# A change to a kernel

A Trainium2 kernel in raw Bass. Each change is traced through the code before it is run; then its result is given, and at the end why.

## The inputs

From the reference program:

~~~python
kernel_name = 'mk_macaron_d1_jaxref_r4_9a4957'
~~~

The reference program's inputs, by name, type and shape:

~~~text
L0_attn_x: float32 [4, 1024, 256]
L0_attn_ln_w: float32 [256]
L0_attn_ln_b: float32 [256]
L0_attn_W_in: float32 [256, 1120]
L0_attn_conv_w: float32 [4, 1, 544]
L0_attn_conv_b: float32 [544]
L0_attn_A_log: float32 [64]
L0_attn_Dp: float32 [64]
L0_attn_dt_bias: float32 [64]
L0_attn_rms_w: float32 [512]
L0_attn_W_out: float32 [512, 256]
L0_ffn_router_w: float32 [8, 256]
L0_ffn_w1: float32 [8, 256, 512]
L0_ffn_w2: float32 [8, 512, 256]
~~~

## The kernel

This version passes the check below. Parts that the changes do not touch are left out, as marked.

~~~python
import math
from contextlib import ExitStack
import concourse.bass as bass
from concourse import mybir
F32, F16, U8 = mybir.dt.float32, mybir.dt.float16, mybir.dt.uint8
U32, I32 = mybir.dt.uint32, mybir.dt.int32
ALU = mybir.AluOpType
ACT = mybir.ActivationFunctionType
AX = mybir.AxisListType
ds = bass.ds
P = 128
B, T, D = 4, 1024, 256
E, HID = 8, 512
QT = P // B
NT = B * T // P
KD, KH = D // P, HID // P
HT = NT // 2
UNIT = 64
CAP = UNIT * P
NS = 48
WSCALE = 64.0
WN = E * KD * HID
# ... lines 23 to 25 left out
DI, DS_, DC, NH = 512, 16, 4, 64
HP = DI // NH
NB = DI // P
C_ID, C_HALF, C_QM, C_IOTA, C_ECAP, C_TAB, C_OCT, C_TOK, C_PAD, C_UNIT = range(10)
GT_, NG = 4, 8
HG = NG // 2
PACK = 8
PHASES = (((4, 24), (6, 8), (8, 39)), ((3, 16), (5, 16), (6, 8), (8, 31)))
OLD = (4, 5)
TILES = (2 * NT * P + E * (P - 1)) // P
LT = -(-TILES // PACK) * PACK
# ... lines 37 to 49 left out
def settled(r):
    i = [groups for groups, _ in PHASES[r]].index(OLD[r]) + 1
    left = 2 * OLD[r] * GT_ + E - 1 - first_tile(r, i)
    for _, n in PHASES[r][i:-1]:
# ... lines 54 to 66 stand in the diff
A_LOG_MAX = 88.0
LOG1P = ((0.4144192636013031, -0.962152361869812, 0.0742628201842308),
         (0.45970457792282104, -0.6549577116966248, 0.5710303783416748),
         (0.5534895062446594, -0.04552553594112396, 0.9979274272918701),
         (0.6860160827636719, 0.692435622215271, 0.5205329060554504))
C_W = [P, P, QT, E, E, NS, NS, 2 * (NT + 1), LT, E + 1]
C_OFF = [sum(C_W[:i]) for i in range(len(C_W) + 1)]
V_LNW, V_LNB, V_CW, V_CB, V_RMS, V_DTB, V_DP, V_AL = range(8)
# ... lines 75 to 78 left out
def slot_of(r, s):
    return r * LT + s
# ... lines 81 to 86 left out
def takes(r, s):
    return sum(1 for m in TILE_AT if m % NTAKE == 0 and m <= slot_of(r, s))
# ... lines 89 to 92 left out
    def link(self, ins):
        self.n += 1
        ins.then_inc(self.sem, 1)
        self.eng.wait_ge(self.sem, self.n)
def build(nc, a, out):
    with ExitStack() as ctx:
        def sb(name, shape, dt=F32):
            return ctx.enter_context(nc.sbuf_tensor(name, shape, dt))
        def sem(name):
            return ctx.enter_context(nc.semaphore(name))
        banks = [ctx.enter_context(nc.psum_tensor(f"bank{i}", [P, 512], F32)) for i in range(6)]
# ... lines 104 to 106 left out
        weights = sb("weights", [P, 4 * 2 * WN], U8)
        halves = [weights[:, i * 2 * WN:(i + 1) * 2 * WN].bitcast(F16) for i in range(4)]
        w1, w2 = dict(zip("hl", halves[0:2])), dict(zip("hl", halves[2:4]))
        X = sb("X", [P, NT * D])
        rw = sb("rw", [P, KD * E])
        cst = sb("cst", [P, C_OFF[-1]])
        cst16 = sb("cst16", [P, 6 * P], F16)
        def const(i, n=None):
            return cst[:, C_OFF[i]:C_OFF[i] + (n or C_W[i])]
        ident = const(C_ID)
        ident16, before16, ones16, upto16, past16, chunk16 = (cst16[:, i * P:(i + 1) * P] for i in range(6))
        mv = sb("mv", [P, 2 * NT])
# ... lines 119 to 125 stand in the diff
        lake = sb("lake", [P, LAKE])
        used = [0]
        def carve(cols, dt=F32, rows=P, of=arena):
            n = cols * (1 if dt != F16 else 0) or cols // 2
            at, used[0] = used[0], used[0] + n
            assert used[0] <= (ARENA if of is arena else LAKE), used[0]
            v = of[0:rows, at:at + n]
            return v if dt == F32 else v.bitcast(dt)
# ... lines 134 to 137 left out
        drow32 = [carve(GT_ * ROW // 2, of=lake) for p in range(2)]
        xT = [carve(2 * 2 * D, F16, of=lake) for p in range(2)]
        drow32 += [carve(GT_ * ROW // 2, of=lake) for p in range(2)]
        drow = [t.bitcast(F16) for t in drow32]
# ... lines 142 to 145 left out
        ixf = sb("ixf", [P, 2 * GT_])
# ... lines 147 to 149 left out
        ed = [sb(f"ed{p}", [P, GT_]) for p in range(2)]
        den = sb("den", [P, GT_])
        rk = sb("rk", [P, GT_ * E])
        prod = sb("prod", [P, 2 * GT_ * E])
        counted = [sb(f"counted{p}", [P, E]) for p in range(2)]
# ... lines 155 to 163 stand in the diff
        ntf = sb("ntf", [P, 2 * E])
        avail = sb("avail", [P, 2 * E])
        cum = sb("cum", [P, 2 * E])
# ... lines 167 to 173 left out
        tabe = sb("tabe", [P, LT])
        tabi = sb("tabi", [1, LT // 2], I32)
        octf = sb("octf", [1, NS + NS // PACK])
# ... lines 177 to 184 stand in the diff
        hl = [carve(HID, F16) for p in range(HB)]
        ysb = [carve(D) for p in range(YB)]
        experts_end = used[0]
# ... lines 188 to 195 stand in the diff
        bd = carve(NH * B * HP)
        GT = carve(DI)
        xo = [carve(D), sb("xo", [P, D])]
        used[0] = experts_end
        diagD = carve(DI)
        upto = carve(QT * P, F16)
# ... lines 202 to 245 left out
        def S(name):
            if name not in s:
                s[name] = sem(name)
            return s[name]
        def hold(eng, name):
            eng.sem_inc(S(f"held_{name}"), 1)
        def until(routing, label):
            for at in routing:
                if at == label:
# ... lines 255 to 262 stand in the diff
        ov = out.rearrange("b (k t) d -> k b t d", t=QT)
        NCHUNK = E
# ... lines 265 to 287 left out
        def weight_part(k):
            n, j = k // 2, k % 2
            w, at = (w1, w2)[n // NCHUNK], (n % NCHUNK) * 1024 + j * 512
            return n, w["h"][:, at:at + 512], w["l"][:, at:at + 512], stage[n % NSTAGE][:, j * 512:(j + 1) * 512]
        def split_high(act, k):
            n, hi, lo, raw = weight_part(k)
            act.wait_ge(S(f"stage_in{n % NSTAGE}"), 16 * (n // NSTAGE + 1))
            act.activation(hi, raw, ACT.Copy, scale=WSCALE).then_inc(S("high_done"), 1)
# ... lines 296 to 302 left out
        def route_dve(dve, r, chain):
            g0 = r * NG
            if r == 0:
# ... lines 306 to 308 left out
                dve.scalar_tensor_tensor(out=by_half[:, :, 1], in0=rw[:, :].rearrange("p (c e) -> p c e", e=E), scalar=WSCALE,
                                         in1=by_half[:, :, 0], op0=ALU.mult, op1=ALU.subtract).then_inc(S("rw_low"), 1)
            def start_count():
                dve.tensor_copy(counted[0][:, :], const(C_ECAP)).then_inc(S("counted"), 1)
            def stats(g):
# ... lines 314 to 324 left out
                dve.tensor_scalar(row(var, g, GT_), v, EPS, None, ALU.add).then_inc(S("var"), 1)
            def norm(g):
                dve.wait_ge(S("rstd"), g0 + g + 1)
# ... lines 328 to 334 left out
            def low(g):
                d = drow[g % HG].rearrange("p (j c) -> p j c", c=ROW)
                for h in range(2):
                    q = 2 * g0 + pair(g, h)
                    dve.wait_ge(S("hi"), q + 1)
                    dve.tensor_tensor(d[:, 2 * h:2 * h + 2, D:2 * D], xh[q % 4].rearrange("p (j c) -> p j c", c=D),
                                      d[:, 2 * h:2 * h + 2, 0:D], ALU.subtract).then_inc(S("lo"), 1)
            oh4 = oh[:, :].rearrange("p (j two e) -> p j two e", two=2, e=E)
            rk4 = rk[:, :].rearrange("p (j e) -> p j e", e=E)
            pr4 = prod[:, :].rearrange("p (j two e) -> p j two e", two=2, e=E)
            def choose(g):
                dve.wait_ge(S("logit_ps"), 2 * g0 + pair(g, 1) + 1)
# ... lines 347 to 352 left out
                dve.tensor_tensor(dm[g % 2][:, :], top[:, :, 1], top[:, :, 0], ALU.subtract).then_inc(S("dm"), 1)
# ... lines 354 to 357 left out
                chain.link(dve.tensor_tensor(oh[:, :].rearrange("p (c e) -> p c e", e=E),
                                          const(C_IOTA).unsqueeze(1).to_broadcast([P, 2 * GT_, E]),
                                          ixf[:, :].unsqueeze(2).to_broadcast([P, 2 * GT_, E]), ALU.is_equal))
                chain.link(dve.tensor_tensor(ohb[g % 2][:, :].rearrange("p (j e) -> p j e", e=E), oh4[:, :, 0], oh4[:, :, 1],
                                          ALU.add))
# ... lines 363 to 368 stand in the diff
                                          counted[p][:, :].unsqueeze(1).to_broadcast([P, GT_, E]), ALU.add))
# ... lines 370 to 390 stand in the diff
                two = groups > OLD[r]
                cols, j = -(-n // PACK) * PACK, 2 * E if two else E
                dve.wait_ge(S("counted"), r * (NG + 1) + groups + 1)
                chain.link(dve.tensor_tensor(cnt[:, 0:E], counted[groups % 2][:, :], const(C_ECAP), ALU.subtract))
                if last:
                    dve.tensor_copy(padi[:, :], counted[0][0:1, :]).then_inc(S("pad"), 1)
# ... lines 397 to 458 left out
            if r:
                dve.wait_ge(S("m_intra"), NT)
            norm(0)
            low(0)
            for g in range(NG):
# ... lines 464 to 476 left out
                if r == 0 and g == HG:
                    for k in range(2 * NCHUNK, 2 * NCHUNK + 6):
                        split_low(dve, k)
                if g + 1 < NG:
                    low(g + 1)
# ... lines 482 to 489 stand in the diff
                        split_low(dve, k)
                if r == 0 and g == HG:
# ... lines 492 to 494 left out
                    for late in range(HG + 2, NG):
                        stats(late)
                    yield ("stats", NG - 1)
# ... lines 498 to 504 stand in the diff
            if r == 0:
                act.wait_ge(S("const_in"), 48)
                by_half = rwf[:, :].rearrange("p (c two e) -> p c two e", two=2, e=E)
                act.activation(by_half[:, :, 0], rw[:, :].rearrange("p (c e) -> p c e", e=E), ACT.Copy, scale=WSCALE)\
                    .then_inc(S("rw_high"), 1)
            def turned_rows(g):
                for h in range(2):
# ... lines 512 to 515 left out
                    act.activation(xT[h][:, :], banks[h][:, :].bitcast(F16), ACT.Copy).then_inc(S("xt"), 1)
            def rows(g):
                d = drow[g % HG].rearrange("p (j c) -> p j c", c=ROW)
                if g0 + g >= HG:
                    act.wait_ge(S(f"scat_{g % HG}"), 16 * 2 * GT_ * ((g0 + g) // HG))
# ... lines 521 to 528 left out
            def ratio(g):
                act.wait_ge(S("dm"), g0 + g + 1)
                act.activation(ed[g % 2][:, :], dm[g % 2][:, :], ACT.Exp, scale=1.0 / WSCALE).then_inc(S("ed"), 1)
# ... lines 532 to 552 left out
        def route_pe(pe, r):
            g0 = r * NG
# ... lines 555 to 557 left out
            def turned_rows(g):
                for h in range(2):
# ... lines 560 to 563 left out
                    to = banks[h][:, :].bitcast(F16)
                    for x in range(2):
                        for c in range(2 * KD):
                            at = (2 * h + x) * ROW + c * P
# ... lines 568 to 570 left out
            def logits(g):
                for h in range(2):
                    q = 2 * g0 + pair(g, h)
                    pe.wait_ge(S("xt"), q + 1)
                    if g0 + g:
                        pe.wait_ge(S("ohb"), g0 + g)
# ... lines 577 to 583 left out
            def ranks(g):
                pe.wait_ge(S("ohb"), g0 + g + 1)
                if g0 + g:
                    pe.wait_ge(S("slot"), g0 + g)
                o, to = ohb[g % 2], rank_ps
# ... lines 589 to 597 left out
            for g in range(NG):
                ranks(g)
                yield ("ranks", g)
                if g == 0 and r:
                    pe.wait_ge(S("m_GT"), NT)
                    pe.wait_ge(S("m_x"), NT)
# ... lines 604 to 608 left out
        def route_pool(pool, r):
            g0 = r * NG
# ... lines 611 to 613 left out
            def power_of(g):
                pool.wait_ge(S("var"), g0 + g + 1)
                hold(pool, "pool")
                pool.tensor_tensor(row(rstd, g, GT_), row(var, g, GT_), row(mhalf, g, GT_), ALU.pow).then_inc(S("rstd"), 1)
            def spare():
                hold(pool, "pool")
                for i in range(SPARE):
                    pool.dma_start(disp[E * CAP + i * P:E * CAP + (i + 1) * P, :], zrow[:, :]).then_inc(S("spare"), 16)
            power_of(0)
            power_of(1)
            yield ("power", 1)
            if r == 0:
                pool.memset(zrow[:, :], 0.0).then_inc(S("zrow_set"), 1)
# ... lines 627 to 633 stand in the diff
                if g + 2 < (NG if r else HG + 2):
                    power_of(g + 2)
                    yield ("power", g + 2)
                pool.wait_ge(S("slot"), g0 + g + 1)
                pool.wait_ge(S("lo"), 2 * g0 + pair(g, 1) + 1)
                pool.wait_ge(S("tok"), g0 + g + 1)
                hold(pool, "pool")
# ... lines 641 to 647 stand in the diff
                        power_of(late)
                    yield ("power", NG - 1)
        def pads(eng, r, experts):
            eng.wait_ge(S("zrow_set"), 2)
            eng.wait_ge(S("pad"), r + 1)
            for e in experts:
                at = eng.value_load(padi[0:1, e:e + 1], min_val=0, max_val=(E - 1) * CAP + NT * P)
                eng.dma_start(disp[ds(at, P), :], zrow[:, :]).then_inc(S("padded"), 16)
        def sent(eng, r, groups):
            for j in range(HG):
                uses = len(range(j, r * NG + groups, HG))
                if uses:
                    eng.wait_ge(S(f"scat_{j}"), 16 * 2 * GT_ * uses)
        def padded(eng, r):
            eng.wait_ge(S("padded"), 16 * E * (r + 1))
            eng.wait_ge(S("spare"), 16 * SPARE)
        COMBINE_AT, LOAD_AT, STORE_AT = 53, 57, 58
        EARLY = TILES - COMBINE_AT
# ... lines 666 to 673 left out
        def pool_tail(r, s):
            return s >= last_first(r) + XIN
        def rows_in(r, s):
            m = slot_of(r, s)
            return sum(16 if pool_tail(*TILE_AT[j]) else 32 for j in TILE_AT if j <= m and j % XIN == m % XIN)
        def tails_in(r, s):
# ... lines 680 to 686 stand in the diff
                i = phase_of(r, s)
                if s == first_tile(r, i):
                    if s == last_first(r):
                        pads(sp, r, range(0, E, 2))
                    sp.wait_ge(S("table"), phase_no(r, i) + 1)
                at = first_row(sp, words, r, s)
# ... lines 693 to 698 left out
                was = before(XIN, r, s)
                if was:
# ... lines 701 to 710 stand in the diff
                    if s == LOAD_AT:
                        all_stored(sp, number(r, settled(r)))
                    n = TILES - LOAD_AT
                    for k in range((s - LOAD_AT) * EARLY // n, (s - LOAD_AT + 1) * EARLY // n):
# ... lines 715 to 721 left out
        def experts_store(pool, r, routing, turns=()):
            until(routing, ("sent", 3, 2 * GT_ - 1) if r else ("power", NG - 1))
            words = {}
            for s in range(TILES):
                n = number(r, s)
                if s + XIN < TILES and pool_tail(r, s + XIN):
                    if s == last_first(r):
                        pool.wait_ge(S("table"), phase_no(r, len(PHASES[r]) - 1) + 1)
                        padded(pool, r)
                        sent(pool, r, NG)
                    at = first_row(pool, words, r, s + XIN)
# ... lines 733 to 739 stand in the diff
                hold(pool, "pool")
                place = slot_of(r, s) % NIDX
                pool.indirect_dma_start(ychosen, bass.IndirectOffsetOnAxis(ap=didx[:, place:place + 1], axis=0),
                                        ysb[n % YB][:, :], None).then_inc(S(f"yst_{n % YB}"), 16)
# ... lines 744 to 752 left out
        def experts_pe(pe, r, routing, turns=()):
            until(routing, ("logits", 4) if r else ("turned", 5))
            words = {}
# ... lines 756 to 774 left out
            def up(s):
                n, at = number(r, s), slot_of(r, s) % XIN
                pe.wait_ge(S(f"xin_{at}"), rows_in(r, s))
# ... lines 778 to 790 left out
            def down(s):
                n = number(r, s)
                pe.wait_ge(S("hl"), n + 1)
                if n >= 2:
                    pe.wait_ge(S("ysb"), n - 1)
# ... lines 796 to 815 left out
        def down_ps(n):
            return banks[4 + n % 2][:, 0:D]
        ACT_AT = ({1: ("rows", 6), 2: ("ratio", 5), 4: ("turned", 6), 8: ("rows", 7), 9: ("ratio", 6), 11: ("turned", 7),
                   14: ("ratio", 7)},
# ... lines 820 to 826 stand in the diff
            def relu(s):
                n = number(r, s)
# ... lines 829 to 833 left out
                act.activation(hr[n % 2][:, :], up_ps(n)[:, :], ACT.Relu, scale=1.0 / WSCALE).then_inc(S("hr"), 1)
# ... lines 835 to 838 left out
            def yout(s):
                n = number(r, s)
# ... lines 841 to 847 stand in the diff
                if s >= 2:
                    yout(s - 2)
                if s in ACT_AT[r]:
                    until(routing, ACT_AT[r][s])
                if s in ACT_TURNS and r == 0:
# ... lines 853 to 866 left out
        def experts_dve(dve, r, routing, chain, turns=()):
            def take(s0):
                w = min(NTAKE, TILES - s0)
                if pool_tail(r, s0):
                    dve.wait_ge(S(f"tail_in{slot_of(r, s0) // NTAKE % 2}"), tails_in(r, s0))
                for s in range(s0, s0 + w):
                    if not pool_tail(r, s):
                        dve.wait_ge(S(f"xin_{slot_of(r, s) % XIN}"), rows_in(r, s))
                    was = before(NIDX, r, s)
                    if was:
# ... lines 877 to 888 stand in the diff
                if n >= 2:
                    dve.wait_ge(S("hl"), n - 1)
                dve.tensor_tensor(hq[n % 2][:, :], hr[n % 2][:, :], hr[n % 2][:, :], ALU.mult).then_inc(S("hq"), 1)
# ... lines 892 to 895 left out
                dve.tensor_tensor(hl[n % HB][:, :], hq[n % 2][:, :], hh[n % HB][:, :], ALU.subtract).then_inc(S("hl"), 1)
            until(routing, ("place", 3) if r else ("split",))
            for s in range(TILES):
                low(number(r, s))
                if s % NTAKE == 1:
                    take(s - 1)
                if s in DVE_AT[r]:
                    until(routing, DVE_AT[r][s])
                if s in DVE_TURNS and r == 0:
# ... lines 905 to 934 stand in the diff
            for b in range(B):
                act.dma_start(out[b].rearrange("(k t) d -> t k d", t=QT)[:, g * n:(g + 1) * n, :],
                              X[b * QT:(b + 1) * QT, g * n * D:(g + 1) * n * D].rearrange("t (k d) -> t k d", d=D))\
# ... lines 938 to 956 left out
        def after(eng, name, count):
            if count > 0:
                eng.wait_ge(S(name), count)
        def inside(k):
            return 0 <= k < NT
# ... lines 962 to 969 left out
        def mamba_dve(dve, routing, chain):
# ... lines 971 to 976 left out
            for n in range(3):
# ... lines 978 to 981 left out
                dve.tensor_tensor(rest_of_bias[:, :], rest_of_bias[:, :], part, ALU.subtract).then_inc(S("m_one"), 1)
# ... lines 983 to 991 left out
            dve.tensor_scalar(negA[:, :], negA[:, :], -1.0, None, ALU.mult).then_inc(S("m_negA"), 1)
            dve.wait_ge(S("m_negA"), 1)
            def stats(k):
                dve.wait_ge(S("m_xsum"), 32 * (k + 1))
# ... lines 996 to 999 left out
                dve.tensor_scalar(ma[:, 9:10], ma[:, 7:8], 1.0 + EPS, EPS * EPS, ALU.mult, ALU.add).then_inc(S("m_va"), 1)
            def norm(k):
                dve.wait_ge(S("m_ra"), k + 1)
                after(dve, "m_xm", k)
                dve.tensor_scalar(xn[:, :], Xk(k), ma[:, 6:7], ma[:, 11:12], ALU.subtract, ALU.mult).then_inc(S("m_xn"), 1)
                dve.tensor_scalar(ma[:, 12:13], ma[:, 10:11], 1.0, None, ALU.add).then_inc(S("m_shift"), 1)
                dve.scalar_tensor_tensor(out=ma[:, 13:14], in0=ma[:, 6:7], scalar=-1.0, in1=ma[:, 10:11],
                                         op0=ALU.mult, op1=ALU.mult).then_inc(S("m_shift"), 1)
            def steps(k):
# ... lines 1009 to 1017 left out
                dve.tensor_scalar(a_[:, :], a_[:, :], CLAMP * DOWN, ASCALE / DOWN, ALU.max, ALU.mult).then_inc(S("m_log"), 1)
            def rest_of_log(k):
# ... lines 1020 to 1022 left out
                dve.tensor_tensor(a16[p][:, NH:2 * NH], a_[:, :], a16[p][:, 0:NH], ALU.subtract).then_inc(S("m_a"), 1)
            def conv(k):
# ... lines 1025 to 1027 left out
                for c in range(DC - 1):
                    for j in range(NB + 1):
# ... lines 1030 to 1032 left out
                        dve.scalar_tensor_tensor(out=o, in0=taps(p, c, QT)[:, j], scalar=vc(V_CW, j * DC + c, 1), in1=o,
                                                 op0=ALU.mult, op1=ALU.add).then_inc(S("m_tap"), 1)
# ... lines 1035 to 1055 left out
            def gate_in(k):
                dve.wait_ge(S("m_tz"), k + 1)
                dve.scalar_tensor_tensor(out=gz[k % 2][:, :], in0=tz[:, :], scalar=1.0, in1=banks[3][:, :],
                                         op0=ALU.add, op1=ALU.mult).then_inc(S("m_gz"), 1)
# ... lines 1060 to 1083 left out
            def gate(k):
# ... lines 1085 to 1087 left out
                dve.tensor_tensor(G[:, :], yi[p][:, :], gz[p][:, :], ALU.mult).then_inc(S("m_G"), 1)
# ... lines 1089 to 1130 left out
        def mamba_pool(pool, routing):
# ... lines 1132 to 1146 left out
            def add_out(k):
                pool.wait_ge(S("m_x"), k + 1)
                pool.wait_ge(S("m_xm"), k + 1)
                pool.dma_start(Xk(k), xo[k % 2][:, :], accum_op=ALU.add).then_inc(S("m_xout"), 16)
            def add_carried(k):
                pool.wait_ge(S("m_yd"), k + 1)
                pool.wait_ge(S("m_yi"), k + 1)
                pool.dma_start(yi[k % 2][:, :], yc[:, :], accum_op=ALU.add).then_inc(S("m_car"), 16)
            def add_state(k):
                pool.wait_ge(S("m_hn"), k + 1)
                pool.wait_ge(S("m_Hd"), k + 1)
                pool.dma_start(Hs[:, :], hn[:, :], accum_op=ALU.add).then_inc(S("m_state"), 16)
            def add_turned(k):
                p = k % 2
                pool.wait_ge(S("m_yw"), 64 * (k + 1))
# ... lines 1162 to 1170 stand in the diff
                if inside(i + 3):
                    add_choice(i + 3, 0)
                    yield ("choice", i + 3, 0)
# ... lines 1174 to 1189 left out
                    add_turned(i)
                if i == NT:
                    until(routing, ("sent", 0, 2 * GT_ - 1))
# ... lines 1193 to 1201 stand in the diff
                sp.wait_ge(S("m_dtx"), k + 1)
                after(sp, "m_intra", k)
                for b in range(B):
                    sp.dma_start(bd[b * QT:(b + 1) * QT, b * DI:(b + 1) * DI], dtx[k % 2][b * QT:(b + 1) * QT, :])\
                        .then_inc(S("m_bd"), 16)
            def move(k):
# ... lines 1208 to 1211 left out
                for j in range(4):
                    sp.dma_start(whole.rearrange("(b t) (j c) -> j t b c", b=B, j=4)[j],
                                 y1[j * QT:(j + 1) * QT, :].rearrange("t (b c) -> t b c", b=B)).then_inc(S("m_yw"), 16)
            yield from mamba_load(sp)
# ... lines 1216 to 1230 stand in the diff
            act.wait_ge(S("m_in"), 16 * 6)
            act.wait_ge(S("m_alog"), 2)
            act.activation(negA[:, :], negA[:, :], ACT.Exp).then_inc(S("m_expA"), 1)
            act.wait_ge(S("table"), len(PHASES[0]))
# ... lines 1235 to 1246 stand in the diff
                act.activation(ee[:, :], sums_ps, ACT.Exp, scale=1.0 / ASCALE).then_inc(S("m_ee"), 1)
            def decays(k, g):
# ... lines 1249 to 1256 left out
            def turned_gate(k):
                act.wait_ge(S("m_GTp"), k + 1)
                after(act, "m_o", k)
                act.activation(GT[:, :], banks[1][:, :], ACT.Copy).then_inc(S("m_GT"), 1)
            def gate_in(k):
# ... lines 1262 to 1264 left out
                act.activation(tz[:, :], banks[3][:, :], ACT.Tanh, scale=0.5).then_inc(S("m_tz"), 1)
            def shifted(k):
                act.wait_ge(S("m_shift"), 2 * (k + 1))
                act.activation(Xk(k), Xk(k), ACT.Identity, scale=ma[:, 12:13], bias=ma[:, 13:14]).then_inc(S("m_xm"), 1)
            def normed(k):
                act.wait_ge(S("m_xT"), k + 1)
                after(act, "m_z", k - 1)
                for c in range(KD):
                    m = act.activation(xnT[k % 2][:, c * P:(c + 1) * P], banks[0][:, c * P:(c + 1) * P], ACT.Identity,
                                       scale=vc(V_LNW, c, 1), bias=vc(V_LNB, c, 1))
                m.then_inc(S("m_xnT"), 1)
            def out_of_heads(k):
                after(act, "m_yw", 64 * k)
                act.wait_ge(S("m_intra"), k + 1)
                act.activation(y1[:, :].rearrange("t (b r e) -> t r b e", b=B, e=HP),
                               banks[6][:, :].rearrange("t (r b e) -> t r b e", b=B, e=HP), ACT.Copy).then_inc(S("m_y1"), 1)
            def tanh_conv(k):
# ... lines 1282 to 1285 left out
                act.activation(th[:, :], cv[k % 2][:, :], ACT.Tanh, scale=0.5).then_inc(S("m_th"), 1)
            def steps(k):
# ... lines 1288 to 1290 left out
                act.activation(v_[:, :], v_ps, ACT.Copy).then_inc(S("m_v"), 1)
                act.wait_ge(S("m_abs"), 2 * k + 1)
                act.activation(e_[:, :], vabs[:, :], ACT.Exp, scale=-1.0).then_inc(S("m_abs"), 1)
            def factors(k):
# ... lines 1295 to 1304 left out
            def channels_bc(k):
# ... lines 1306 to 1310 left out
                act.activation(taps(p, DC - 1, QT)[:, NB], banks[2][:, 0:P].rearrange("p (b t) -> p b t", t=QT),
                               ACT.Copy).then_inc(S("m_Ub"), 1)
            def channels(k):
# ... lines 1314 to 1317 left out
                for j in range(NB):
                    act.activation(cv[p][:, j * P:(j + 1) * P], banks[1][:, j * P:(j + 1) * P], ACT.Identity,
                                   scale=vc(V_CW, j * DC + DC - 1, 1), bias=vc(V_CB, j, 1))
                act.activation(taps(p, DC - 1, QT)[:, 0:NB], banks[1][:, :].rearrange("p (j b t) -> p j b t", b=B, t=QT),
                               ACT.Copy).then_inc(S("m_U"), 1)
            def high_log(k):
                act.wait_ge(S("m_log"), k + 1)
                after(act, "m_Lp", 4 * (k - 1))
                act.activation(a16[k % 2][:, 0:NH], a_[:, :], ACT.Copy).then_inc(S("m_high"), 1)
            def spread_c(k):
                act.wait_ge(S("m_g"), k + 1)
                after(act, "m_inter", k - 1)
                act.activation(cm[k % 2][:, :], bc[k % 2][B * DS_:, :], ACT.Copy).then_inc(S("m_cm"), 1)
            def finish(k):
# ... lines 1332 to 1334 left out
                act.activation(xo[k % 2][:, :], banks[5][:, 0:D], ACT.Identity, scale=mss[:, 2:3]).then_inc(S("m_x"), 1)
            def skipped(k):
                act.wait_ge(S("m_xdp"), k + 1)
                after(act, "m_G", k - 1)
                act.activation(yi[k % 2][:, :], banks[3][:, :], ACT.Copy).then_inc(S("m_yd"), 1)
            def state(k):
                act.wait_ge(S("m_sp"), k + 1)
                after(act, "m_state", 16 * k)
                act.activation(hn[:, :], banks[7][:, 0:DI // 2], ACT.Copy).then_inc(S("m_hn"), 1)
            def turned_b(k):
                act.wait_ge(S("m_cbp"), k + 1)
                act.wait_ge(S("m_cb"), k + 1)
                act.activation(bt[k % 2][:, :], bt_ps, ACT.Copy).then_inc(S("m_bt"), 1)
            for i in range(FIRST, LAST):
                if inside(i):
# ... lines 1350 to 1358 stand in the diff
                    decays(i, 3)
                if inside(i - 1):
# ... lines 1361 to 1397 left out
        def mamba_pe(pe, routing):
# ... lines 1399 to 1533 left out
            pe.wait_ge(S("m_upto"), 16)
# ... lines 1535 to 1610 left out
def constants():
# ... lines 1612 to 1614 left out
    same = p // QT == q // QT
    parts = {
        C_ID: p == q,
        C_HALF: np.where(p < B * DS_, 0.25, 0.5) * (p % (B * DS_) // DS_ == q // QT),
        C_QM: p % QT <= np.arange(QT)[None, :],
        C_IOTA: np.broadcast_to(np.arange(E)[None, :], (P, E)),
# ... lines 1621 to 1627 stand in the diff
    }
    c32 = np.concatenate([np.asarray(parts[i], np.float32) for i in range(len(C_W))], axis=1)
    c16 = np.concatenate([p == q, p < q, np.ones((P, P), bool), same & (p <= q), same & (p > q),
                          p // QT == q % (B * DS_) // DS_], axis=1).astype(np.float16)
    s_, t = np.arange(P)[None, None, :], np.arange(QT)[None, :, None]
    r_ = np.arange(P)[:, None, None]
    upto = (r_ // QT == s_ // QT) & (r_ > s_) & (r_ % QT <= t)
    return np.ascontiguousarray(c32), c16, upto.reshape(P, QT * P).astype(np.float16)
def kernel(**inputs):
# ... lines 1637 to 1640 left out
    c32, c16, upto = constants()
# ... lines 1642 to 1664 left out
~~~

## The check

Each version is built for the chip and then run in the instruction-level simulator with its race detector on. The run must end, and the outputs must be finite and agree with the reference within bounds. A version can fail by a data race, a semaphore race, a deadlock, NaN or inf, wrong values, a read of memory that it has not written, or a refusal by the build. The simulator fills memory that was never written with NaN and refuses most reads of bytes that still belong to an earlier tile.

## Change 1, to the kernel above

~~~diff
--- before.py
+++ after.py
@@ -54,13 +54,14 @@
         left -= min(max(left - E, 0), n)
     return last_first(r) + left
 XIN, YB, HB = 8, 3, 3
-ROW = 2 * D + 6
+TAIL = 5
+ROW = 2 * D + 2 * TAIL
 SPARE = TILES - 2 * NT
 NTAKE = 4
 NIDX, NYL = 20, 8
 NSTAGE = 8
 XTH_FREE = 2 * (NSTAGE + 3)
-ARENA, LAKE = 8984, 8952
+ARENA, LAKE = 9000, 8952
 CLAMP = -110.0
 DOWN = 2.0 ** -20
 ASCALE = 128.0
@@ -119,7 +120,7 @@
         var = sb("var", [P, NT])
         rstd = sb("rstd", [P, NT])
         mhalf = sb("mhalf", [P, NT])
-        disp = nc.dram_tensor("disp", (E * CAP + SPARE * P, ROW), F16, kind="Internal").ap()
+        disp = nc.dram_tensor("disp", (E * CAP + SPARE * P, ROW // 2), F32, kind="Internal").ap()
         turned_y = nc.dram_tensor("turned_y", (2 * P, DI), F32, kind="Internal").ap()
         ychosen = nc.dram_tensor("ychosen", (2 * NT * P + 2 * P * LT, D), F32, kind="Internal").ap()
         arena = sb("arena", [P, ARENA])
@@ -155,9 +156,9 @@
         slotf = sb("slotf", [P, 2 * GT_])
         sloti = [sb(f"sloti{p}", [P, 2 * GT_], U32) for p in range(4)]
         didx = sb("didx", [P, NIDX], U32)
-        place = [sb(f"place{p}", [P, 3 * NTAKE]) for p in range(2)]
-        wts = sb("wts", [P, 2 * NT])
-        zrow = sb("zrow", [P, ROW], F16)
+        place = [sb(f"place{p}", [P, 4 * NTAKE]) for p in range(2)]
+        share = sb("share", [P, NIDX])
+        zrow = sb("zrow", [P, ROW // 2])
         cnt = sb("cnt", [P, 2 * E])
         padi = sb("padi", [1, E], I32)
         nti = sb("nti", [P, 2 * E], I32)
@@ -177,8 +178,8 @@
         octi = sb("octi", [1, LT // PACK], I32)
         used[0] = 0
         xTh = [carve(4 * P, F16) for p in range(XIN)]
-        tails = carve(XIN * 3)
-        xtail = [tails[:, p * 3:(p + 1) * 3].bitcast(F16) for p in range(XIN)]
+        tails = carve(XIN * TAIL)
+        xtail = [tails[:, p * TAIL:(p + 1) * TAIL] for p in range(XIN)]
         hr = [carve(HID) for p in range(2)]
         hq = [carve(HID) for p in range(2)]
         hh = [carve(HID, F16) for p in range(HB)]
@@ -188,8 +189,8 @@
         used[0] = 0
         stage = [carve(1024) for p in range(NSTAGE)]
         used[0] = 0
-        yl = [carve(2 * D, of=lake) for p in range(NYL)]
-        yg = [sb(f"yg{p}", [P, 2 * D]) for p in range(2)]
+        yls = carve(NYL * 2 * D, of=lake)
+        yl = [yls[:, p * 2 * D:(p + 1) * 2 * D] for p in range(NYL)]
         st = sb("st", [P, 6 * GT_])
         used[0] = 0
         R = carve(NH * QT)
@@ -255,8 +256,6 @@
                     return
         def Xk(k):
             return X[:, ds(k * D, D)] if not isinstance(k, int) else X[:, k * D:(k + 1) * D]
-        def tail(t):
-            return t[:, 2 * D:ROW].bitcast(F32)
         def row(t, k, n):
             return t[:, ds(k * n, n)]
         xv = a["x"].rearrange("b (k t) d -> k b t d", t=QT)
@@ -363,6 +362,9 @@
                 dve.sem_inc(S("ohb"), 1)
             def place_rows(g):
                 p, ranks = g % 2, rank_ps
+                words = drow32[g % HG].rearrange("p (j c) -> p j c", c=ROW // 2)
+                dve.wait_ge(S("ed"), g0 + g + 1)
+                dve.tensor_scalar(den[:, :], ed[p][:, :], 1.0, 2.0 * WSCALE, ALU.add, ALU.mult)
                 dve.wait_ge(S("rank_ps"), g0 + g + 1)
                 dve.wait_ge(S("counted"), r * (NG + 1) + g + 1)
                 chain.link(dve.tensor_tensor(rk4, ranks[:, 0:GT_ * E].rearrange("p (j e) -> p j e", e=E),
@@ -370,21 +372,14 @@
                 dve.tensor_tensor(counted[1 - p][:, :], counted[p][:, :], ranks[:, GT_ * E:(GT_ + 1) * E], ALU.add)\
                     .then_inc(S("counted"), 1)
                 for x in range(2):
-                    m = dve.tensor_tensor(pr4[:, :, x], oh4[:, :, x], rk4, ALU.mult)
-                chain.link(m)
-                chain.link(dve.tensor_reduce(slotf[:, :], prod[:, :].rearrange("p (c e) -> p c e", e=E), AX.X, ALU.add))
+                    dve.tensor_tensor(pr4[:, :, x], oh4[:, :, x], rk4, ALU.mult)
                 if g0 + g >= HG:
                     dve.wait_ge(S(f"scat_{g % HG}"), 16 * 2 * GT_ * ((g0 + g) // HG))
-                first = drow32[g % HG].rearrange("p (j c) -> p j c", c=ROW // 2)[:, :, D + 2]
-                chain.link(dve.tensor_copy(first, ixf[:, :].rearrange("p (j two) -> p j two", two=2)[:, :, 0]))
+                chain.link(dve.reciprocal(words[:, :, D + 3], den[:, :]))
+                dve.tensor_tensor(words[:, :, D + 4], words[:, :, D + 3], ed[p][:, :], ALU.mult)
+                dve.tensor_copy(words[:, :, D + 2], ixf[:, :].rearrange("p (j two) -> p j two", two=2)[:, :, 0])
+                chain.link(dve.tensor_reduce(slotf[:, :], prod[:, :].rearrange("p (c e) -> p c e", e=E), AX.X, ALU.add))
                 dve.tensor_copy(sloti[g % HG][:, :], slotf[:, :]).then_inc(S("slot"), 1)
-            def weights_of(g):
-                p = g % 2
-                dve.wait_ge(S("ed"), g0 + g + 1)
-                wt = wts[:, :].rearrange("p (k two) -> p k two", two=2)[:, g * GT_:(g + 1) * GT_]
-                chain.link(dve.tensor_scalar(den[:, :], ed[p][:, :], 1.0, 2.0 * WSCALE, ALU.add, ALU.mult))
-                chain.link(dve.reciprocal(wt[:, :, 0], den[:, :]))
-                dve.tensor_tensor(wt[:, :, 1], wt[:, :, 0], ed[p][:, :], ALU.mult).then_inc(S("wts"), 1)
             def table(i):
                 groups, n = PHASES[r][i]
                 last, at = groups == NG, first_tile(r, i)
@@ -482,8 +477,6 @@
                     yield ("low", g + 1)
                 if not ahead:
                     place_rows(g)
-                if g:
-                    weights_of(g - 1)
                 yield ("place", g)
                 if r == 0 and g < HG:
                     for k in range(g * 4, g * 4 + 4):
@@ -498,7 +491,6 @@
                 for i, (groups, _) in enumerate(PHASES[r]):
                     if groups == g + 1:
                         yield from table(i)
-            weights_of(NG - 1)
         logit_ps, rank_ps = banks[2][:, 0:GT_ * 2 * E], banks[3][:, 0:(GT_ + 1) * E]
         def route_act(act, r):
             g0 = r * NG
@@ -627,7 +619,7 @@
                 pool.wait_ge(S("zrow_set"), 1)
                 pool.wait_ge(S("const_in"), 48)
                 hold(pool, "pool")
-                pool.tensor_copy(tail(zrow)[:, 0:2], const(C_TOK)[:, 2 * NT:]).then_inc(S("zrow_set"), 1)
+                pool.tensor_copy(zrow[:, D:D + 2], const(C_TOK)[:, 2 * NT:]).then_inc(S("zrow_set"), 1)
                 pool.wait_ge(S("zrow_set"), 2)
                 spare()
             for g in range(NG):
@@ -641,7 +633,7 @@
                 for i in range(2 * GT_):
                     j = i // 2
                     pool.indirect_dma_start(disp, bass.IndirectOffsetOnAxis(ap=sloti[g % HG][:, i:i + 1], axis=0),
-                                            drow[g % HG][:, j * ROW:(j + 1) * ROW], None).then_inc(S(f"scat_{g % HG}"), 16)
+                                            drow32[g % HG][:, j * (ROW // 2):(j + 1) * (ROW // 2)], None).then_inc(S(f"scat_{g % HG}"), 16)
                     yield ("sent", g, i)
                 if r == 0 and g == HG:
                     for late in range(HG + 2, NG):
@@ -680,7 +672,7 @@
             b = slot_of(r, s) // NTAKE
             return sum(16 for j in TILE_AT if j // NTAKE <= b and j // NTAKE % 2 == b % 2 and pool_tail(*TILE_AT[j]))
         SP_TURNS = {26: ("weights", "wo"), 28: ("weights", "wz"), 30: ("weights", "wx"), 32: ("weights", "wbc"), 33: ("weights", "wdt"),
-                    34: ("weights", None), 50: ("load", 0), 51: ("load", 1), 58: ("load", 2), 66: ("load", 3)}
+                    34: ("weights", None)}
         def experts_sync(sp, r, turns=()):
             words = {}
             for s in range(TILES):
@@ -701,10 +693,10 @@
                     sp.wait_ge(S("up"), number(*was) + 1)
                     sp.wait_ge(S("didx"), takes(*was))
                 x = slot_of(r, s) % XIN
-                sp.dma_start(xTh[x].rearrange("p (c t) -> p c t", t=P), disp[ds(at, P), 0:2 * D], transpose=True)\
+                sp.dma_start(xTh[x].rearrange("p (c t) -> p c t", t=P), disp[ds(at, P), 0:D].bitcast(F16), transpose=True)\
                     .then_inc(S(f"xin_{x}"), 16)
                 if not pool_tail(r, s):
-                    sp.dma_start(xtail[x], disp[ds(at, P), 2 * D:ROW]).then_inc(S(f"xin_{x}"), 16)
+                    sp.dma_start(xtail[x], disp[ds(at, P), D:]).then_inc(S(f"xin_{x}"), 16)
                 if s in SP_TURNS and r == 0:
                     until(turns, SP_TURNS[s])
                 if r and s >= LOAD_AT:
@@ -733,7 +725,7 @@
                     pool.wait_ge(S("didx"), takes(*before(XIN, r, s + XIN)))
                     hold(pool, "pool")
                     x = slot_of(r, s + XIN) % XIN
-                    pool.dma_start(xtail[x], disp[ds(at, P), 2 * D:ROW])\
+                    pool.dma_start(xtail[x], disp[ds(at, P), D:])\
                         .then_inc(S(f"tail_in{slot_of(r, s + XIN) // NTAKE % 2}"), 16)
                 pool.wait_ge(S("didx"), takes(r, s))
                 pool.wait_ge(S("ysb"), n + 1)
@@ -820,7 +812,7 @@
                   {1: ("rows", 5), 2: ("ratio", 4), 4: ("turned", 5), 9: ("rows", 6), 10: ("ratio", 5), 11: ("turned", 6),
                    15: ("rows", 7), 16: ("ratio", 6), 17: ("turned", 7), 20: ("ratio", 7)})
         PADS_AT = (20, 28)
-        ACT_TURNS = {44: ("setup",), 50: ("choices", 0), 52: ("choices", 1), 59: ("shifted", 0), 61: ("normed", 0), 64: ("factors", 0),
+        ACT_TURNS = {44: ("setup",), 59: ("shifted", 0), 61: ("normed", 0), 64: ("factors", 0),
                      65: ("channels", 0), 67: ("high", 0), 70: ("sums", 0), 73: ("shifted", 1), 75: ("normed", 1), 77: ("tanh", 0)}
         def experts_act(act, r, routing, turns=()):
             until(routing, ("turned", 4) if r else ("turned", 5))
@@ -841,7 +833,9 @@
                 act.wait_ge(S("down"), n + 1)
                 if n >= YB:
                     act.wait_ge(S(f"yst_{n % YB}"), 16 * (n // YB))
-                act.activation(ysb[n % YB][:, :], down_ps(n), ACT.Copy).then_inc(S("ysb"), 1)
+                act.wait_ge(S("didx"), takes(r, s))
+                place = slot_of(r, s) % NIDX
+                act.activation(ysb[n % YB][:, :], down_ps(n), ACT.Identity, scale=share[:, place:place + 1]).then_inc(S("ysb"), 1)
             for s in range(TILES + 2):
                 if s < TILES:
                     relu(s)
@@ -877,12 +871,14 @@
                         n = number(*was)
                         dve.wait_ge(S(f"yst_{n % YB}"), 16 * (n // YB + 1))
                 m = slot_of(r, s0)
-                x = tails.rearrange("p (s c) -> p s c", c=3)[:, m % XIN:m % XIN + w]
+                x = tails.rearrange("p (s c) -> p s c", c=TAIL)[:, m % XIN:m % XIN + w]
                 pl = place[m // NTAKE % 2]
-                other, at, pad = pl[:, 0:w], pl[:, NTAKE:NTAKE + w], pl[:, 2 * NTAKE:2 * NTAKE + w]
-                chain.link(dve.tensor_tensor(other, x[:, :, 2], tabe[:, s0:s0 + w], ALU.not_equal))
-                chain.link(dve.tensor_tensor(at, x[:, :, 0], other, ALU.add))
+                same, at, pad, first = (pl[:, i * NTAKE:i * NTAKE + w] for i in range(4))
+                chain.link(dve.tensor_tensor(same, x[:, :, 2], tabe[:, s0:s0 + w], ALU.is_equal))
+                dve.tensor_tensor(at, x[:, :, 0], same, ALU.subtract)
+                dve.tensor_tensor(first, x[:, :, 3], same, ALU.mult)
                 chain.link(dve.tensor_tensor(pad, x[:, :, 1], const(C_PAD)[:, s0:s0 + w], ALU.mult))
+                dve.tensor_tensor(share[:, m % NIDX:m % NIDX + w], first, x[:, :, 4], ALU.max)
                 dve.tensor_tensor(didx[:, m % NIDX:m % NIDX + w], at, pad, ALU.add).then_inc(S("didx"), 1)
             def low(n):
                 dve.wait_ge(S("hr"), n + 1)
@@ -905,30 +901,33 @@
                     until(turns, DVE_TURNS[s])
                 if r and s >= COMBINE_AT:
                     combine(dve, s - COMBINE_AT)
-        def chosen(k):
+        def both_chosen(k):
             return ychosen[ds(k * (2 * P), 2 * P), :].rearrange("(p j) d -> p (j d)", j=2)
+        def chosen(k, j):
+            return ychosen[k * 2 * P:(k + 1) * 2 * P, :].rearrange("(p j) d -> j p d", j=2)[j]
         def all_stored(eng, tiles):
             for p in range(YB):
                 eng.wait_ge(S(f"yst_{p}"), 16 * len(range(p, tiles, YB)))
         def combine_load(sp, k):
             if k >= NYL:
                 sp.wait_ge(S("yl_used"), k - NYL + 1)
-            sp.dma_start(yl[k % NYL], chosen(k)).then_inc(S(f"yl_{k % NYL}"), 16)
+            sp.dma_start(yl[k % NYL], both_chosen(k)).then_inc(S(f"yl_{k % NYL}"), 16)
         def combine_sync(sp):
             all_stored(sp, 2 * TILES)
             for k in range(EARLY, NT):
                 combine_load(sp, k)
-        def combine(dve, k):
-            y = yl[k % NYL]
-            dve.wait_ge(S(f"yl_{k % NYL}"), 16 * (k // NYL + 1))
-            dve.scalar_tensor_tensor(out=Xk(k), in0=y[:, 0:D], scalar=row(wts, 2 * k, 1), in1=Xk(k),
-                                     op0=ALU.mult, op1=ALU.add).then_inc(S("xhalf"), 1)
-            dve.wait_ge(S("xhalf"), k + 1)
-            dve.scalar_tensor_tensor(out=Xk(k), in0=y[:, D:2 * D], scalar=row(wts, 2 * k + 1, 1), in1=Xk(k),
-                                     op0=ALU.mult, op1=ALU.add).then_inc(S("yl_used"), 1)
+        def combine(dve, k, n=1):
+            m = k % NYL
+            for i in range(k, k + n):
+                dve.wait_ge(S(f"yl_{i % NYL}"), 16 * (i // NYL + 1))
+            y = yls[:, m * 2 * D:(m + n) * 2 * D].rearrange("p (k two d) -> p k two d", two=2, d=D)
+            to = X[:, k * D:(k + n) * D].rearrange("p (k d) -> p k d", d=D)
+            dve.tensor_tensor(to, to, y[:, :, 0], ALU.add).then_inc(S("xhalf"), n)
+            dve.wait_ge(S("xhalf"), k + n)
+            dve.tensor_tensor(to, to, y[:, :, 1], ALU.add).then_inc(S("yl_used"), n)
         def combine_dve(dve):
-            for k in range(EARLY, NT):
-                combine(dve, k)
+            for k in range(EARLY, NT, 2):
+                combine(dve, k, 2)
         def store_rows(act, g):
             n = NT // 8
             act.wait_ge(S("yl_used"), n * (g + 1))
@@ -1162,9 +1161,10 @@
                 pool.wait_ge(S("m_car"), 16 * (k + 1))
                 pool.dma_start(yi[p][:, :], turned_y[p * P:(p + 1) * P, :], accum_op=ALU.add).then_inc(S("m_sum"), 16)
             def add_choice(k, j):
-                pool.wait_ge(S("m_yg"), 2 * k + j + 1)
+                if k == 0 and j == 0:
+                    all_stored(pool, settled(0))
                 after(pool, "m_xsum", 16 * (2 * k + j))
-                pool.dma_start(Xk(k), yg[k % 2][:, j * D:(j + 1) * D], accum_op=ALU.add).then_inc(S("m_xsum"), 16)
+                pool.dma_start(Xk(k), chosen(k, j), accum_op=ALU.add).then_inc(S("m_xsum"), 16)
             for i in range(FIRST, LAST):
                 if inside(i):
                     add_carried(i)
@@ -1193,9 +1193,6 @@
                 if inside(i - 1):
                     add_out(i - 1)
         def mamba_sync(sp):
-            def load(k):
-                after(sp, "m_xsum", 32 * (k - 1))
-                sp.dma_start(yg[k % 2][:, :], chosen(k)).then_inc(S(f"yg_{k % 2}"), 16)
             def spread(k):
                 if k == 0:
                     sp.wait_ge(S("m_zeroed"), 2)
@@ -1216,15 +1213,11 @@
             sp.wait_ge(S("stage_used"), 4 * NCHUNK)
             yield ("weights", None)
             sp.dma_start(upto[:, :], a["upto"]).then_inc(S("m_upto"), 16)
-            all_stored(sp, settled(0))
             for i in range(FIRST, LAST):
                 if i == OVER:
                     all_stored(sp, TILES)
                 if inside(i):
                     move(i)
-                if inside(i + 5):
-                    load(i + 5)
-                    yield ("load", i + 5)
                 if inside(i + 1):
                     spread(i + 1)
         def mamba_act(act, routing):
@@ -1235,12 +1228,6 @@
             for j in range(HG):
                 act.wait_ge(S(f"scat_{j}"), 16 * 2 * GT_ * 2)
             yield ("setup",)
-            def choices(k):
-                p = k % 2
-                act.wait_ge(S(f"yg_{p}"), 16 * (k // 2 + 1))
-                for j in range(2):
-                    act.activation(yg[p][:, j * D:(j + 1) * D], yg[p][:, j * D:(j + 1) * D], ACT.Identity,
-                                   scale=row(wts, 2 * k + j, 1)).then_inc(S("m_yg"), 1)
             def sums(k):
                 act.wait_ge(S("m_ep"), k + 1)
                 after(act, "m_Hd", k)
@@ -1350,9 +1337,6 @@
                     skipped(i)
                     decays(i, 0)
                     decays(i, 1)
-                if inside(i + 4):
-                    choices(i + 4)
-                    yield ("choices", i + 4)
                 if inside(i):
                     state(i)
                     decays(i, 2)
@@ -1621,7 +1605,7 @@
         C_ECAP: np.broadcast_to(CAP * np.arange(E)[None, :], (P, E)),
         C_TAB: np.broadcast_to(np.arange(NS)[None, :], (P, NS)),
         C_OCT: np.broadcast_to(float(E) ** (np.arange(NS)[None, :] % PACK), (P, NS)),
-        C_TOK: np.stack([2 * (p + P * np.arange(NT + 1)[None, :]), (p >= 0) & (np.arange(NT + 1)[None, :] == NT)],
+        C_TOK: np.stack([2 * (p + P * np.arange(NT + 1)[None, :]) + 1, (p >= 0) & (np.arange(NT + 1)[None, :] == NT)],
                         axis=2).reshape(P, -1),
         C_PAD: np.broadcast_to(2 * P * np.arange(LT)[None, :], (P, LT)),
         C_UNIT: np.broadcast_to(UNIT * np.arange(E + 1)[None, :], (P, E + 1)),
~~~

### Trace

1. The diff, in order.
 - Constants: `TAIL = 5`, `ROW` 518 to 522, `ARENA` 8984 to 9000, `LAKE` stays 8952.
 - `disp` becomes F32 with 261 columns. `place` grows to 16 columns, `wts` goes, `share` [P, 20] arrives, and `zrow` is F32 [P, 261].
 - `tails` holds 5 words per slot. `yg` goes and `yls` is one 4096-word carve. `tail()` goes.
 - `place_rows` waits `ed` and writes words D+2, D+3, D+4; `weights_of` goes.
 - Pool: `zrow` header and scatter source. Sync and Pool: transposed load and tail load.
 - `yout` waits `didx` and scales by `share`. `take` has new arithmetic.
 - `combine` gets pairs and increments of `n`.
 - `add_choice` reads `ychosen` by DMA; `load` and `choices` go with their turns.
 - `C_TOK` gets +1.

2. Space. Arena gains 64 B, `place` 32, `zrow` 8, `share` 80. `yg` frees 4096 and `wts` 256. The total shrinks. Arena: `tails` goes from 24 to 40 words, exactly the 16 added. Lake: four `drow32` of 4*522//2 = 1044 words and two `xT` of 512 give 5200, up from 5168. The printed lake carves fit 8952. Further lake carves in left-out lines are not visible, so that bound is partly open.

3. Row layout. 522//2 = 261 = 256 + 5, so `disp[..., D:]` is five words, matching `xtail`. The words are token, pad flag, first expert, first weight, second weight. Who writes each? Words D and D+1 are written under the `tok` signal in left-out lines, as before. `place_rows` writes D+2 to D+4. `zrow` is fully memset, then its D:D+2 is set. All five have a writer.

4. DVE order in `place_rows`. `den` is written without a link; the `rk4` instruction that follows is linked, so an intervening instruction and a completed wait lie before `reciprocal`. The products are followed by the linked `reciprocal`, so `tensor_reduce` sees them. `words[D+4]` reads D+3 after that link. The writes of D+4 and D+2 precede the linked reduce, and `slot` is incremented after that. Pool waits `slot` before scattering. Does group g+4 overwrite a row in flight? `dve.wait_ge(S(f"scat_{g % HG}"), ...)` stands before the first word write, and before `sloti`. Closed.

5. Does waiting `ed` for g, rather than g-1, close a cycle? ACT order is rows(g+1), ratio(g), turned(g+1), as `ACT_AT` shows (rows 6, ratio 5, turned 6). rows(g+1) needs norm(g+1) from DVE; in the visible branch `low(g + 1)` precedes `if not ahead: place_rows(g)`. Startup for r=1: DVE needs place 3 and so ratio 3, which precedes turned 4, where ACT starts. For r=0, turned 5 covers ratio 4. Later: ratio 6 in r=0 comes at ACT s=9, after yout(7), so DVE may reach place 6 only after low(7). `DVE_AT` and the `ahead` branch are left out, so this cannot be shown either way. The second phase boundary at 24 and the third at 32 leave room after ratio 5 (s=2) and ratio 7 (s=14).

6. `ed[g % 2]` reuse: ratio(g+2) waits `dm` from choose(g+2). The read now sits in place_rows(g), earlier than the removed `weights_of(g)` in iteration g+1. The margin grows.

7. `take`, by value. If the tile's expert is the first choice, same = 1, at = (2t+1)-1 = 2t, and share = max(w0, w1). The second weight is w0*exp(dm/WSCALE) with dm ≤ 0, so the max is w0. Otherwise at = 2t+1 and share = max(0, w1) = w1. Pads: both weights are 0, so share is 0. The highest pad row is 2*(127+4096)+1 + 256*71 = 26623, below 8192 + 256*72 = 26624. In bounds.

8. `take`, by order. `at` and `first` are unlinked, then `pad` is linked; `share` and `didx` read after that. `share` is written before the `didx` increment. ACT waits `takes(r, s)`. For s=0 that is the take at DVE s=1, which needs relu(1); ACT issues yout(0) at s=2, after relu(1). For s=68 the take covers w = 71-68 = 3 tiles at DVE s=69, and yout(68) is at ACT s=70. No cycle. Reuse after 20 slots: `take` waits `yst` of the tile 20 slots back, whose store followed `ysb`, hence the ACT read of `share`. Closed.

9. `yout` reads PSUM on ScalarE with a [P,1] scale; the Trainium skill's page "ScalarE: Activation LUTs" permits a per-partition pointer scale. The factor 1/(2*64*(1+ed)) moves from `choices` and the combine to here unchanged.

10. Direct accumulation. The source `chosen(k, j)` is row 2p+j of block k, and both sides are F32, issued from Pool. Is the data landed? settled(0): left = 32+7-24 = 15, then 15 - min(7, 8) = 8, giving 32+8 = 40. `all_stored(pool, settled(0))` waits on tiles 0..39. Could Pool block itself by meeting this before it issued tile 39? The old choice 0 waited on ACT's `choices` at s=50, after yout(48), which needed `yst` of tile 45; a turn placed before that store would have hung. So Pool's turn lies past 45, and 40 tiles are issued.

11. Blocks k ≥ 16 need all 71 tiles, and Pool has no visible wait of its own. The old sync code issued load(16) at i=11 after the `OVER` wait, so `OVER` ≤ 11 if that load was safe. Sync still does `all_stored(sp, TILES)`, then move(11), raising `m_yw`; Pool's `add_turned(11)` waits `m_yw` 64*12. Choice 16 is issued at i=13. The completion passes through sync to Pool, so the read is ordered.

12. X(k) against routing readers: the stores waited on derive from scatters of rows built from X(k). `m_xsum` serialises the two accumulates, which matters because the page "DMA: Bandwidth & Descriptors" says overlapping accumulates lose writes. Round 1 stores to block k derive from X(k) after stats(k), which waits 32*(k+1). No overwrite of a pending read.

13. `combine` in pairs. EARLY = 71-53 = 18; k = 18, 20, ..., 30 gives m = 2, 4, 6, 0, 2, 4, 6, and no slice crosses 8. Both loads are waited. Load k needs `yl_used` ≥ k-7: load 25 needs 18, the value when the pairs start. The last pair brings `yl_used` to 32, and `store_rows` for g=7 waits 32. Increments of 2 on a compute instruction: the Trainium skill's main page, "Trainium Kernel Development and Optimization", lists compute semaphores as incrementing by 1. A build objection is possible, but none is shown; the waits themselves are monotone and met.

14. `disp[ds(at, P), 0:D].bitcast(F16)` on a register offset: 256 F32 words become 512 F16 elements with an even byte start, 2-byte for the transpose. Whether the builder scales a register offset in a bitcast is not printed.

15. Weighing. No fault follows from the printed lines. The riskiest new access is Pool's direct DMA read of `ychosen`; it closes by `all_stored(pool, settled(0))` for early blocks and by the `OVER` wait through `m_yw` for late ones. Remaining doubts are the hidden `ahead` branch with the earlier `ed` wait, the increment of 2, and the dynamic bitcast. The forecast is a pass.

Verdict before the run: it passes the check (chance of passing: 73 in 100).

### Result

The version deadlocked.

~~~text
DeadlockException: Deadlock detected!
simulate(): machine quiescent with 5 timeline(s) still parked — deadlock:
  Core 0: PE waits for SP, SP waits for DVE, DVE waits for ACT, ACT waits for PE.
  Core 0: PE is stuck at I-22426 (EventSemaphore, just before kernel.py:1459): m_upto (Sem138) is 0 and must be >= 16. SP I-1696 (DMACopy, kernel.py:1215) would add 16, but comes 14 instructions after I-35873, where SP is stuck.
  Core 0: SP is stuck at I-35873 (FusedRegOps, just before kernel.py:696): didx (Sem132) is 15 and must be >= 16. DVE I-12862 (TensorTensor, kernel.py:882) would add 1, but comes 11 instructions after I-12844, where DVE is stuck; 20 more instructions would add to it.
  Core 0: DVE is stuck at I-12844 (EventSemaphore, just before kernel.py:887): hr (Sem168) is 61 and must be >= 62. ACT I-4627 (Activation, kernel.py:826) would add 1, but comes 1 instruction after I-4626, where ACT is stuck; 80 more instructions would add to it.
  Core 0: ACT is stuck at I-4626 (EventSemaphore, just before kernel.py:826): up (Sem131) is 61 and must be >= 62. PE I-22476 (Matmult, kernel.py:780) would add 1, but comes 33 instructions after I-22426, where PE is stuck; 80 more instructions would add to it.
  Core 0: PL is stuck at I-9382 (EventSemaphore, just before kernel.py:734): ysb (Sem172) is 59 and must be >= 60. ACT I-4634 (Activation, kernel.py:838) would add 1, but comes 5 instructions after I-4626, where ACT is stuck; 82 more instructions would add to it.
~~~

## Trying a fix

PE waits for `m_upto` to reach 16, but SP has not issued the `upto` load because it is parked at `didx` 16. Slot 60 has `takes` 16, and eight slots later SP is at tile 68. DVE must pass `low(61)`, which needs `hr` 62, before `take(60)` can give that count. ACT waits for `up` 62 from PE, which closes the ring. `mamba_sync` issues the load only after `yield ("weights", None)`. The old turn `("load", 0)` at tile 50 carried the generator past that line. The change removed all four load turns, so SP stops at tile 34's yield and resumes only after all 71 tiles. The other removed load turns drove nothing else visible. The repair must issue the load before PE's wait. A yield just behind it, reached by a turn at tile 50, restores the old place; moving the load to tile 34 could meet an earlier user of the arena.

~~~diff
--- before.py
+++ after.py
@@ -673,5 +673,5 @@
             return sum(16 for j in TILE_AT if j // NTAKE <= b and j // NTAKE % 2 == b % 2 and pool_tail(*TILE_AT[j]))
         SP_TURNS = {26: ("weights", "wo"), 28: ("weights", "wz"), 30: ("weights", "wx"), 32: ("weights", "wbc"), 33: ("weights", "wdt"),
-                    34: ("weights", None)}
+                    34: ("weights", None), 50: ("upto",)}
         def experts_sync(sp, r, turns=()):
             words = {}
@@ -1214,4 +1214,5 @@
             yield ("weights", None)
             sp.dma_start(upto[:, :], a["upto"]).then_inc(S("m_upto"), 16)
+            yield ("upto",)
             for i in range(FIRST, LAST):
                 if i == OVER:
~~~

SP now issues the `upto` load at tile 50, eighteen tiles before the wait where it parked, so `m_upto` reaches 16 and the ring opens. The turn adds no wait, and `stage_used` was already waited for. The arena total stays exactly 9000 words. The run had not reached the late direct accumulations from `ychosen`, the paired combine or round 1's earlier `ed` wait; a race or second deadlock there remains the main risk. Chance of passing: 77 in 100.

The patched version passed the check.

The pass confirms the cure: the load is issued before the tile loads that depend on it, with the removed loads left out and no new wait. The load need not be issued before PE reaches its wait, as the paragraph before the patch has it: it is enough that SP's queue holds it ahead of SP's own `didx` wait at tile 68. The fear of an earlier arena user at tile 34 guesses at left-out lines; `sp.wait_ge(S("stage_used"), 4 * NCHUNK)` already covers the printed `stage` buffers there. The patched version was not run on a chip. Neither the increments of 2 nor the direct accumulation was tested alone.

## Why change 1 failed

The deciding rule comes from the code and the message: on one engine's queue, a wait cannot be met by an instruction queued behind another that depends, through other engines, on that wait. Before the change, `50: ("load", 0)` protected these lines by resuming the generator past its yield. A chip would hang too (not run); the Trainium skill's page "Debugging Trainium Hangs" names unsatisfiable semaphore waits as a cause.

The trace in hindsight. No step visited the resume points of `mamba_sync`; steps 5 and 10 placed turns of ACT and Pool only. Step 1 recorded only that "`load` and `choices` go with their turns", and later steps followed the data of those blocks: who reads `ychosen`, and which stores are waited on. It was assumed that removing a turn removes only its own work.

The diff context showed otherwise: `yield ("weights", None)` stands directly before the `upto` load, and every later entry of `SP_TURNS` is deleted. `pe.wait_ge(S("m_upto"), 16)` is printed in the body of `mamba_pe`. ACT still has `61: ("normed", 0)`, whose `m_xT` wait belongs to the interleaved mamba work, a sign that PE enters that generator before the tiles end. That PE needs the load so early is confirmed only by the message.

Step 11 treated SP only from `OVER` onward, so step 15's list of doubts omitted the fault. Two recounted numbers hold: 40 settled tiles and the 5200-word lake sum. Step 7's highest pad row does not: `take` indexes `C_PAD` by tile, and the last of the 71 tiles is 70, so the highest row is 8447 + 256*70 = 26367. Its 26623 is only an upper bound, and the conclusion that the row is in bounds stands.

To carry over. When a change deletes turns that resume a generator, list every instruction between the last yield still reached and the yields no longer reached. Check whether another engine waits on one of them before the queue can reach it.
